# A change to a kernel

A Trainium2 kernel in Tile. Each change is traced through the code before it is run; then its result is given, and at the end why.

## The inputs

From the reference program:

~~~python
kernel_name = 'mk_cond_resid_d2_seqx_r2_08221c'
_drawn_inputs = setup_inputs
def setup_inputs(seed: int=0):
    np.random.seed(seed)
    _w = jnp.asarray
    def _rec_inputs():
        import jax
        import jax.numpy as jnp
        _rk = jax.random.key(seed)
        x = -0.0003929 + 0.9999 * jax.random.normal(jax.random.fold_in(_rk, 1), (4, 1024, 1024), jnp.float32)
        _lenS = 1024 - jax.random.randint(jax.random.fold_in(_rk, 7), (4,), 0, max(1, 1024 // 4) + 1, jnp.int32)
        _lenS2 = 1024 - jax.random.randint(jax.random.fold_in(_rk, 8), (4,), 0, max(1, 1024 // 4) + 1, jnp.int32)
        cond_2048 = 0.00782532 + 1.00527 * jax.random.normal(jax.random.fold_in(_rk, 11), (4, 1024), jnp.float32)
        return (x, cond_2048)
    x, cond_2048 = _rec_inputs()
    def _L0_cond_setup():
        import jax, jax.numpy as jnp
        import numpy as np
        HEADS = 16
        EPS = 1e-06
        def _rms_norm(x, g):
            xf = x.astype(jnp.float32)
            y = xf * jax.lax.rsqrt(jnp.mean(xf * xf, axis=-1, keepdims=True) + EPS)
            return y.astype(x.dtype) * g
        key = jax.random.key(seed)
        ks = jax.random.split(key, 6)
        b, n, dim, emb_dim = (4, 1024, 1024, 1024)
        d_head = dim // HEADS
        return {'x': jax.random.normal(ks[0], (b, n, dim), jnp.float32), 'emb': jax.random.normal(ks[1], (b, 1, emb_dim), jnp.float32), 'W_emb': jax.random.normal(ks[2], (emb_dim, 2 * dim), jnp.float32) * emb_dim ** (-0.5), 'b_emb': jnp.zeros((2 * dim,), jnp.float32), 'g_norm': jnp.ones((dim,), jnp.float32), 'W_qkv': jax.random.normal(ks[3], (dim, 3 * dim), jnp.float32) * dim ** (-0.5), 'g_q': jnp.ones((d_head,), jnp.float32), 'g_k': jnp.ones((d_head,), jnp.float32), 'W_out': jax.random.normal(ks[4], (dim, dim), jnp.float32) * dim ** (-0.5)}
    _L0_cond_all = _L0_cond_setup()
    _L0_cond_in = {k: v for k, v in _L0_cond_all.items() if k in ('W_emb', 'b_emb', 'g_norm', 'W_qkv', 'g_q', 'g_k', 'W_out')}
    del _L0_cond_all
    def _L1_cond_setup():
        import jax, jax.numpy as jnp
        import numpy as np
        key = jax.random.key(seed)
        k1, k2, k3 = jax.random.split(key, 3)
        B, L, D, K = (4, 2048, 1024, 4)
        x = jax.random.normal(k1, (B, L, D), dtype=jnp.float32)
        w = jax.random.normal(k2, (K, 1, D), dtype=jnp.float32) * 0.1
        b = jax.random.normal(k3, (D,), dtype=jnp.float32) * 0.1
        return {'x': x, 'w': w, 'b': b}
    _L1_cond_all = _L1_cond_setup()
    _L1_cond_in = {k: v for k, v in _L1_cond_all.items() if k in ('b',)}
    del _L1_cond_all
    return {'x': x, 'cond_2048': cond_2048, 'L0_cond_W_emb': _L0_cond_in['W_emb'], 'L0_cond_b_emb': _L0_cond_in['b_emb'], 'L0_cond_g_norm': _L0_cond_in['g_norm'], 'L0_cond_W_qkv': _L0_cond_in['W_qkv'], 'L0_cond_g_q': _L0_cond_in['g_q'], 'L0_cond_g_k': _L0_cond_in['g_k'], 'L0_cond_W_out': _L0_cond_in['W_out'], 'L1_cond_b': _L1_cond_in['b']}
def setup_inputs(seed=0):
    import zlib
    import numpy as np
    out = dict(_drawn_inputs(seed))
    spreads = {'L0_cond_b_emb': (0.0, 0.1),
     'L0_cond_g_norm': (1.0, 0.578),
     'L0_cond_g_q': (1.0, 0.6),
     'L0_cond_g_k': (1.0, 0.6)}
    factors = {}
    for name, (base, spread) in spreads.items():
        noise = np.random.default_rng([zlib.crc32(name.encode()), seed]).standard_normal(out[name].shape)
        drawn = base * np.exp(spread * noise) if base else spread * noise
        out[name] = jnp.asarray(drawn.astype(out[name].dtype))
    for name, factor in factors.items():
        out[name] = (out[name] * factor).astype(out[name].dtype)
    return out
~~~

## The kernel

This version passes the check below.

~~~python
import math
from contextlib import ExitStack
from itertools import accumulate
import concourse.bass as bass
import concourse.tile as tile
from concourse import mybir
from concourse.masks import make_identity
from concourse._compat import with_exitstack
F32 = mybir.dt.float32
AF = mybir.ActivationFunctionType
ALU = mybir.AluOpType
AX = mybir.AxisListType
P = 128
HEADS = 16
EPS = 1e-06
@with_exitstack
def kernel_body(
    ctx: ExitStack,
    tc: tile.TileContext,
    x: bass.AP,
    cond: bass.AP,
    w_emb: bass.AP,
    b_emb: bass.AP,
    g_norm: bass.AP,
    w_qkv: bass.AP,
    g_q: bass.AP,
    g_k: bass.AP,
    w_out: bass.AP,
    conv_b: bass.AP,
    out: bass.AP,
):
    nc = tc.nc
    B, N, DIM = x.shape
    D = DIM // HEADS
    NJ = DIM // P
    NT = N // P
    HN = N // 2
    HT = NT // 2
    TAPS = cond.shape[0]
    PAD = TAPS - 1
    W3 = 3 * P
    KH = NJ // 2
    assert 2 * D == P and HN == 512 and B == TAPS
    const = ctx.enter_context(tc.tile_pool(name="const", bufs=1))
    wpool = ctx.enter_context(tc.tile_pool(name="wpool", bufs=1))
    apool = ctx.enter_context(tc.tile_pool(name="apool", bufs=1))
    small = ctx.enter_context(tc.tile_pool(name="small", bufs=2))
    ps_s = ctx.enter_context(tc.tile_pool(name="ps_s", bufs=2, space=bass.MemoryType.PSUM))
    ps_m = ctx.enter_context(tc.tile_pool(name="ps_m", bufs=3, space=bass.MemoryType.PSUM))
    ps_a = ctx.enter_context(tc.tile_pool(name="ps_a", bufs=1, space=bass.MemoryType.PSUM))
    ctx.enter_context(tc.manual_schedule(engines={mybir.EngineType.PE}))
    turn = [0]
    def evacuate(dst, src):
        turn[0] ^= 1
        if turn[0]:
            nc.scalar.copy(dst, src)
        else:
            nc.vector.tensor_copy(dst, src)
    ident = const.tile([P, P], F32, name="ident")
    make_identity(nc, ident)
    ones = const.tile([P, D], F32, name="ones")
    nc.vector.memset(ones, 1.0)
    R_COND, R_G, R_CB, R_BE = 0, TAPS * NJ, (TAPS + 1) * NJ, (TAPS + 2) * NJ
    R_GQ = R_BE + 2 * NJ
    NR = R_GQ + 2
    rows = apool.tile([P, HN], F32, tag="junk", name="rows", bufs=1)[:NR, :P]
    nc.sync.dma_start(rows[R_COND:R_G, :], cond.rearrange("k (j p) -> (k j) p", p=P))
    nc.sync.dma_start(rows[R_G:R_CB, :], g_norm.rearrange("(j p) -> j p", p=P))
    nc.sync.dma_start(rows[R_CB:R_BE, :], conv_b.rearrange("(j p) -> j p", p=P))
    nc.sync.dma_start(rows[R_BE:R_GQ, :], b_emb.rearrange("(j p) -> j p", p=P))
    for i, g in enumerate((g_q, g_k)):
        for h in range(2):
            nc.sync.dma_start(rows[R_GQ + i : R_GQ + i + 1, h * D : (h + 1) * D], g.rearrange("(o d) -> o d", o=1))
    cols_ps = ps_m.tile([P, 512], F32, tag="m", name="cols_ps")
    nc.tensor.transpose(cols_ps[:, :NR], rows, ident[:NR, :NR])
    cols = const.tile([P, NR], F32, name="cols")
    nc.vector.tensor_copy(cols, cols_ps[:, :NR])
    condT = apool.tile([P, HN], F32, tag="rec", name="condT", bufs=1)
    condT = condT[:, : NJ * B].rearrange("p (j b) -> p j b", b=B)
    nc.vector.tensor_copy(condT, cols[:, R_COND:R_G].rearrange("p (b j) -> p j b", j=NJ))
    gqk = const.tile([P, 1], F32, name="gqk")
    nc.vector.scalar_tensor_tensor(
        gqk,
        cols[:, R_GQ : R_GQ + 1],
        1.0 / math.sqrt(D),
        cols[:, R_GQ + 1 : R_GQ + 2],
        ALU.mult,
        ALU.mult,
    )
    tap_self = const.tile([P, NJ], F32, name="tap_self")
    nc.vector.tensor_scalar_add(tap_self, cols[:, R_COND + PAD * NJ : R_G], 1.0)
    halo = const.tile([P, NJ, PAD], F32, name="halo")
    mod_sb = []
    for g in range(2):
        mod_ps = ps_s.tile([P, 2, HN], F32, tag="s", name=f"mod_ps_{g}")
        for k in range(NJ):
            we = apool.tile([P, 2, HN], F32, tag="sp", name=f"we_{g}_{k}", bufs=10)
            nc.sync.dma_start(
                we, w_emb[k * P : (k + 1) * P, g * DIM : (g + 1) * DIM].rearrange("p (h d) -> p h d", h=2)
            )
            for h in range(2):
                nc.tensor.matmul(
                    mod_ps[:B, h, :], condT[:, k, :], we[:, h, :], start=(k == 0), stop=(k == NJ - 1)
                )
        mod_sb.append(apool.tile([P, DIM], F32, tag=("mx", "sum")[g], name=f"mod_sb_{g}", bufs=1))
        evacuate(mod_sb[g][:B, :], mod_ps[:B].rearrange("p h d -> p (h d)"))
    modT_ps = ps_m.tile([P, 512], F32, tag="m", name="modT_ps")[:, : 2 * NJ * B]
    for c in range(2 * NJ):
        nc.tensor.transpose(
            modT_ps[:, c * B : (c + 1) * B], mod_sb[c // NJ][:B, c % NJ * P : (c % NJ + 1) * P], ident[:B, :B]
        )
    mod = const.tile([P, 2 * NJ, B], F32, name="mod")
    nc.vector.tensor_add(
        mod,
        modT_ps.rearrange("p (c b) -> p c b", b=B),
        cols[:, R_BE:R_GQ].unsqueeze(2).to_broadcast([P, 2 * NJ, B]),
    )
    gain = mod[:, :NJ, :]
    nc.vector.scalar_tensor_tensor(
        gain,
        mod[:, :NJ, :],
        1.0,
        cols[:, R_G:R_CB].unsqueeze(2).to_broadcast([P, NJ, B]),
        ALU.add,
        ALU.mult,
    )
    def rsqrt_(t):
        nc.scalar.activation(t, t, AF.Sqrt)
        nc.vector.reciprocal(t, t)
    class Quarter:
        def __init__(self, b, q):
            self.b, self.q = b, q
        def load(self):
            b, q = self.b, self.q
            ss = small.tile([P, 2, 2], F32, tag="ss", name=f"ss_{b}_{q}")
            rn = small.tile([P, 2], F32, tag="rn", name=f"rn_{b}_{q}")
            self.xt = {}
            for i in range(2):
                t0 = (2 * q + i) * P
                for g in range(2):
                    xt = apool.tile([P, HN], F32, tag="xt", name=f"xt_{b}_{q}_{i}_{g}", bufs=4)
                    nc.sync.dma_start(xt, x[b, t0 : t0 + P, g * HN : (g + 1) * HN])
                    sq = apool.tile([P, HN], F32, tag="junk", name=f"xsq_{b}_{q}_{i}_{g}", bufs=1)
                    nc.scalar.activation(sq, xt, AF.Square, accum_out=ss[:, i, g : g + 1])
                    self.xt[i, g] = xt
            nc.vector.tensor_add(rn, ss[:, :, 0], ss[:, :, 1])
            nc.vector.tensor_scalar(rn, rn, 1.0 / DIM, EPS, ALU.mult, ALU.add)
            rsqrt_(rn)
            for i in range(2):
                for g in range(2):
                    nc.vector.tensor_scalar_mul(self.xt[i, g], self.xt[i, g], rn[:, i : i + 1])
        def chunks(self, g):
            b, q = self.b, self.q
            if g == 0:
                self.xnT = apool.tile([P, NJ, 2 * P], F32, tag="xnT", name=f"xnT_{b}_{q}", bufs=4)
            tp = ps_m.tile([P, 2, 2 * P], F32, tag="m", name=f"xtp_{b}_{q}_{g}")
            for jj in range(2):
                j = 2 * g + jj
                for i in range(2):
                    nc.tensor.transpose(
                        tp[:, jj, i * P : (i + 1) * P],
                        self.xt[i, j // KH][:, j % KH * P : (j % KH + 1) * P],
                        ident,
                    )
            for jj in range(2):
                j = 2 * g + jj
                dst = self.xnT[:, j, :]
                s, t = gain[:, j, b : b + 1], mod[:, NJ + j, b : b + 1]
                if jj:
                    nc.scalar.activation(dst, tp[:, jj, :], AF.Identity, bias=t, scale=s)
                else:
                    nc.vector.tensor_scalar(dst, tp[:, jj, :], s, t, ALU.mult, ALU.add)
    class Pair:
        def __init__(self, b, c):
            self.b, self.c = b, c
            self.qk = {}
        def load(self):
            b, c = self.b, self.c
            self.w = []
            for kh in range(2):
                w = wpool.tile([P, KH, W3], F32, tag="w", name=f"w_{b}_{c}_{kh}", bufs=3)
                for s in range(3):
                    col = s * DIM + c * P
                    nc.sync.dma_start(
                        w[:, :, s * P : (s + 1) * P],
                        w_qkv[kh * HN : (kh + 1) * HN, col : col + P].rearrange("(k p) d -> p k d", p=P),
                    )
                self.w.append(w)
        def begin(self):
            b, c = self.b, self.c
            self.v = apool.tile([P, NT, P], F32, tag="v", name=f"v_{b}_{c}", bufs=3)
            self.qT, self.kT = {}, {}
        def project(self, t, kh):
            b, c = self.b, self.c
            if kh == 0:
                self.pm = ps_m.tile([P, 512], F32, tag="m", name=f"pqkv_{b}_{c}_{t}")
            pm = self.pm
            for k in range(kh * KH, (kh + 1) * KH):
                nc.tensor.matmul(
                    pm[:, :W3],
                    quarters[b, t // 2].xnT[:, k, t % 2 * P : (t % 2 + 1) * P],
                    self.w[k // KH][:, k % KH, :],
                    start=(k == 0),
                    stop=(k == NJ - 1),
                )
            if kh == 0:
                return
            g = t // HT
            if t % HT == 0:
                self.qk[g] = apool.tile([P, HT, 2 * P], F32, tag="qk", name=f"qk_{b}_{c}_{g}", bufs=2)
            nc.scalar.copy(self.qk[g][:, t % HT, :], pm[:, : 2 * P])
            nc.vector.tensor_copy(self.v[:, t, :], pm[:, 2 * P : W3])
            if t % HT == HT - 1:
                self.normalize(g)
        def normalize(self, g):
            b, c = self.b, self.c
            qk = self.qk[g].rearrange("p t (h d) -> p (t h) d", d=D)
            ms = small.tile([P, 4 * HT], F32, tag="ms", name=f"ms_{b}_{c}_{g}")
            for i in range(2):
                sq = apool.tile([P, 2 * HT, D], F32, tag="x", name=f"sq_{b}_{c}_{g}_{i}", bufs=6)
                nc.scalar.activation(sq, qk[:, 2 * HT * i : 2 * HT * (i + 1), :], AF.Square)
                nc.vector.tensor_reduce(ms[:, 2 * HT * i : 2 * HT * (i + 1)], sq, AX.X, ALU.add)
            nc.vector.tensor_scalar(ms, ms, 1.0 / D, EPS, ALU.mult, ALU.add)
            rsqrt_(ms)
            nc.vector.tensor_mul(qk, qk, ms.unsqueeze(2).to_broadcast([P, 4 * HT, D]))
        def transposes(self, g, s):
            b, c = self.b, self.c
            tp = ps_m.tile([P, HN], F32, tag="m", name=f"qkt_{b}_{c}_{g}_{s}")
            for i in range(HT):
                nc.tensor.transpose(
                    tp[:, i * P : (i + 1) * P], self.qk[g][:, i, s * P : (s + 1) * P], ident
                )
            tag = ("qT", "kT")[s]
            dst = apool.tile([P, HN], F32, tag=tag, name=f"{tag}_{b}_{c}_{g}", bufs=3)
            if s:
                nc.vector.tensor_scalar_mul(dst, tp, gqk)
            else:
                nc.scalar.copy(dst, tp)
            (self.qT, self.kT)[s][g] = dst
    class Unit:
        def __init__(self, pr, half):
            self.pr, self.half = pr, half
            self.name = f"{pr.b}_{pr.c}_{half}"
            self.sp = []
        def scores(self, kts):
            pr = self.pr
            for kt in kts:
                ps = ps_s.tile([P, 2, HN], F32, tag="s", name=f"s_{self.name}_{kt}")
                for h in range(2):
                    nc.tensor.matmul(
                        ps[:, h, :],
                        pr.kT[kt // HT][h * D : (h + 1) * D, kt % HT * P : (kt % HT + 1) * P],
                        pr.qT[self.half][h * D : (h + 1) * D, :],
                        start=True,
                        stop=True,
                    )
                sp = apool.tile([P, 2, HN], F32, tag="sp", name=f"sp_{self.name}_{kt}", bufs=10)
                nc.scalar.copy(sp, ps)
                self.sp.append(sp)
                if kt == 1:
                    self.mx = apool.tile([P, 2, HN], F32, tag="mx", name=f"mx_{self.name}", bufs=1)
                if kt:
                    nc.vector.tensor_max(self.mx, self.mx if kt > 1 else self.sp[0], sp)
        def maximum(self):
            tp = ps_s.tile([P, 2 * HT, P], F32, tag="s", name=f"mxt_{self.name}")
            mx = self.mx.rearrange("p h (t q) -> p (h t) q", q=P)
            for i in range(2 * HT):
                nc.tensor.transpose(tp[:, i, :], mx[:, i, :], ident)
            self.m = small.tile([P, 2 * HT], F32, tag="m", name=f"m_{self.name}")
            nc.vector.tensor_reduce(self.m, tp, AX.X, ALU.max)
        def broadcast(self):
            mb = ps_s.tile([P, 2 * HT, P], F32, tag="s", name=f"mb_{self.name}")
            for i in range(2 * HT):
                nc.tensor.transpose(mb[:, i, :], self.m[:, i : i + 1].to_broadcast([P, P]), ident)
            self.mb = mb.rearrange("p (h t) q -> p h (t q)", h=2)
            self.sum = apool.tile([P, 2, HN], F32, tag="sum", name=f"sum_{self.name}", bufs=1)
        def softmax(self, kts):
            for kt in kts:
                sp = self.sp[kt]
                nc.vector.tensor_sub(sp, sp, self.mb)
                nc.scalar.activation(sp, sp, AF.Exp)
                if kt:
                    nc.gpsimd.tensor_tensor(self.sum, self.sum if kt > 1 else self.sp[0], sp, ALU.add)
        def values(self, kts):
            if kts[0] == 0:
                self.pav = ps_a.tile([P, HN], F32, tag="a", name=f"pav_{self.name}")
            for kt in kts:
                for h in range(2):
                    nc.tensor.matmul(
                        self.pav[h * D : (h + 1) * D, :],
                        self.pr.v[:, kt, h * D : (h + 1) * D],
                        self.sp[kt][:, h, :],
                        start=(kt == 0),
                        stop=(kt == NT - 1),
                    )
        def finish(self):
            b, c = self.pr.b, self.pr.c
            tot = ps_m.tile([P, HN], F32, tag="m", name=f"tot_{self.name}")
            for h in range(2):
                nc.tensor.matmul(
                    tot[h * D : (h + 1) * D, :], ones, self.sum[:, h, :], start=True, stop=True
                )
            rec = apool.tile([P, HN], F32, tag="rec", name=f"rec_{self.name}", bufs=1)
            nc.vector.reciprocal(rec, tot)
            oT = apool.tile([P, HN], F32, tag="oT", name=f"oT_{self.name}", bufs=22)
            nc.vector.tensor_mul(oT, self.pav, rec)
            oTs[b, c, self.half] = oT
    class Out:
        def __init__(self, b, j, half):
            self.b, self.j, self.half = b, j, half
            self.name = f"{b}_{j}_{half}"
        def load(self):
            b, j, half = self.b, self.j, self.half
            js = slice(j * P, (j + 1) * P)
            self.xc = apool.tile([P, HT, P], F32, tag="x", name=f"xc_{self.name}", bufs=6)
            nc.sync.dma_start(
                self.xc, x[b, half * HN : (half + 1) * HN, js].rearrange("(t p) d -> p t d", p=P)
            )
            self.w = []
            for kh in range(2):
                w = wpool.tile([P, KH, P], F32, tag="wo", name=f"wo_{self.name}_{kh}", bufs=3)
                nc.sync.dma_start(w, w_out[kh * HN : (kh + 1) * HN, js].rearrange("(k p) d -> p k d", p=P))
                self.w.append(w)
            d = self.w[j // KH][:, j % KH, :]
            nc.vector.tensor_add(d, d, ident)
        def residual(self):
            xp = ps_m.tile([P, 512], F32, tag="m", name=f"xp_{self.name}")
            for i in range(HT):
                nc.tensor.transpose(xp[:, i * P : (i + 1) * P], self.xc[:, i, :], ident)
            self.x1 = apool.tile([P, PAD + HN], F32, tag="x1", name=f"x1_{self.name}", bufs=1)
            nc.scalar.copy(self.x1[:, PAD:], xp)
        def product(self, kh):
            b, j, half, x1 = self.b, self.j, self.half, self.x1
            if kh == 0:
                self.pm = ps_m.tile([P, 512], F32, tag="m", name=f"po_{self.name}")
            for k in range(kh * KH, (kh + 1) * KH):
                nc.tensor.matmul(
                    self.pm,
                    self.w[kh][:, k % KH, :],
                    oTs[b, k, half],
                    start=(k == 0),
                    stop=(k == NJ - 1),
                )
            if kh == 0:
                return
            if half:
                nc.vector.tensor_copy(x1[:, :PAD], halo[:, j, :])
            else:
                nc.vector.memset(x1[:, :PAD], 0.0)
            nc.vector.tensor_add(x1[:, PAD:], x1[:, PAD:], self.pm)
            self.y = apool.tile([P, HN], F32, tag="x", name=f"y_{self.name}", bufs=6)
            nc.scalar.activation(
                self.y,
                x1[:, PAD:],
                AF.Identity,
                bias=cols[:, R_CB + j : R_CB + j + 1],
                scale=tap_self[:, j : j + 1],
            )
            for k in range(PAD - 1, -1, -1):
                r = R_COND + k * NJ + j
                nc.vector.scalar_tensor_tensor(
                    self.y, x1[:, k : k + HN], cols[:, r : r + 1], self.y, ALU.mult, ALU.add
                )
            if half == 0:
                nc.vector.tensor_copy(halo[:, j, :], x1[:, HN : HN + PAD])
        def store(self):
            b, j, half = self.b, self.j, self.half
            tp = ps_m.tile([P, 512], F32, tag="m", name=f"otp_{self.name}")
            for i in range(HT):
                nc.tensor.transpose(
                    tp[:, i * P : (i + 1) * P], self.y[:, i * P : (i + 1) * P], ident
                )
            ot = apool.tile([P, HT, P], F32, tag="x", name=f"ot_{self.name}", bufs=6)
            evacuate(ot.rearrange("p t d -> p (t d)"), tp)
            nc.gpsimd.dma_start(
                out[b, half * HN : (half + 1) * HN, j * P : (j + 1) * P].rearrange("(t p) d -> p t d", p=P), ot
            )
    SHARES = (0.06, 0.15, 0.06, 0.17, 0.16, 0.40)
    LEAD = 3
    quarters, pairs, oTs, outs = {}, {}, {}, {}
    NB = 2 * NJ
    NTILES = B * NJ * NT
    def ahead(T):
        n, t = divmod(T, NT)
        b, c = divmod(n, NJ)
        pieces = []
        if t == 0:
            pairs[b, c] = Pair(b, c)
            pieces.append((0.0, pairs[b, c].load))
        if c == 0 and t % 2 == 0:
            quarters[b, t // 2] = Quarter(b, t // 2)
            pieces.append((0.0, quarters[b, t // 2].load))
        return pieces
    def tile(T):
        n, t = divmod(T, NT)
        b, c = divmod(n, NJ)
        pieces = []
        ends, te = divmod(T - LEAD, NT)
        if ends < 0 or te % HT != HT - 1:
            turns = {}
        else:
            pr = pairs[divmod(ends, NJ)]
            turns = {s: (0.45, lambda s=s: pr.transposes(te // HT, s)) for s in range(2)}
        if turns:
            pieces.append(turns[1])
        if T < NTILES:
            pr_ = pairs[b, c]
            if t == 0:
                pieces.append((0.0, pr_.begin))
            if c == 0 and t % 2 == 0:
                for g in range(4):
                    pieces.append((0.45, lambda g=g: quarters[b, t // 2].chunks(g)))
            pieces.append((2.6, lambda: pr_.project(t, 0)))
            if turns:
                pieces.append(turns[0])
            pieces.append((2.6, lambda: pr_.project(t, 1)))
        elif turns:
            pieces.append(turns[0])
        return pieces
    def out_load(m):
        if m < B * NB and m not in outs:
            b, i = divmod(m, NB)
            outs[m] = Out(b, i % NJ, i // NJ)
            outs[m].load()
    def out_pieces(m):
        return [
            (0.0, lambda: out_load(m)),
            (0.45, lambda: outs[m].residual()),
            (0.0, lambda: out_load(m + 1)),
            (3.5, lambda: outs[m].product(0)),
            (3.5, lambda: outs[m].product(1)),
        ]
    AHEAD = 2
    plan = [2, 1, 1, 1, 1, 1, 1, 1, 1, 1, 1, 1, 1, 1, 1, 0]
    last_plan = [2, 1, 1, 1, 1, 1, 1, 1, 1, 1, 0, 1, 0, 1, 2, 1]
    assert sum(plan) == NB and sum(last_plan) == NB and len(plan) == NB
    late = []
    def store():
        while late:
            late.pop(0)()
    def between(p):
        b, i = divmod(p, NB)
        slots = []
        for T in range(4 * p + NT + LEAD, 4 * p + NT + LEAD + 4):
            slots.append(tile(T) if T < NTILES + LEAD else [])
            if T + AHEAD < NTILES:
                slots[-1] += ahead(T + AHEAD)
        pl = last_plan if b == B - 1 else plan
        ks = range(sum(pl[:i]), sum(pl[: i + 1])) if b else ()
        slots[0].append((0.45, store))
        for a, k in enumerate(ks):
            m = (b - 1) * NB + k
            slots[a] += out_pieces(m)
            if a:
                slots[a].append((0.45, store))
            slots[a].append((0.0, lambda m=m: late.append(outs[m].store)))
        return [piece for slot in slots for piece in slot]
    def cut(pieces, shares):
        ends = list(accumulate(shares))
        total = sum(t for t, _ in pieces)
        stretches, done = [[] for _ in shares], 0.0
        for t, piece in pieces:
            at = (done + t / 2) / max(total, 1e-9) * ends[-1]
            stretches[next((i for i, e in enumerate(ends) if at < e), len(ends) - 1)].append((t, piece))
            done += t
        return stretches
    def run(pieces):
        for _, piece in pieces:
            piece()
    run(ahead(0))
    for T in range(NT + LEAD):
        run(tile(T))
        run(ahead(T + AHEAD))
    LAST = (B - 1) * NB
    own = []
    for m in range(LAST, LAST + NJ - 1):
        own += out_pieces(m) + [(0.45, store), (0.0, lambda m=m: late.append(outs[m].store))]
    last = None
    for p in range(B * NB):
        unit = Unit(pairs[divmod(p // 2, NJ)], p % 2)
        stretches = cut(between(p), SHARES)
        if p == B * NB - 1:
            stretches = cut(between(p), SHARES[:2]) + cut(own, SHARES[2:])
        stretches = iter(stretches)
        def fill():
            run(next(stretches))
        unit.scores((0, 1))
        if last is not None:
            last.values(range(0, HT))
        fill()
        unit.scores((2, 3))
        fill()
        unit.scores((4, 5))
        if last is not None:
            last.values(range(HT, NT))
            last.finish()
        fill()
        unit.scores((6, 7))
        fill()
        unit.maximum()
        fill()
        unit.broadcast()
        steps = [(0, 1), (2, 3), (4, 5), (6, 7)]
        for t, piece in [(1.0, lambda: None)] + next(stretches):
            piece()
            if t >= 1.0 and steps:
                unit.softmax(steps.pop(0))
        for kts in steps:
            unit.softmax(kts)
        last = unit
    last.values(range(NT))
    last.finish()
    for m in range(LAST + NJ - 1, B * NB):
        run(out_pieces(m))
        store()
        late.append(outs[m].store)
    store()
_INS = [
    "x",
    "cond_2048",
    "L0_cond_W_emb",
    "L0_cond_b_emb",
    "L0_cond_g_norm",
    "L0_cond_W_qkv",
    "L0_cond_g_q",
    "L0_cond_g_k",
    "L0_cond_W_out",
    "L1_cond_b",
]
_OUTS = [((4, 1024, 1024), "float32")]
def kernel(**inputs):
    import numpy as _np
    import concourse.bacc as _bacc
    import concourse.tile as _tile
    from concourse import mybir as _mybir
    from concourse.bass_utils import run_bass_kernel_spmd as _run
    nc = _bacc.Bacc("TRN2", target_bir_lowering=False, num_devices=1)
    arrays, args = {}, []
    for name in _INS:
        a = _np.ascontiguousarray(inputs[name])
        arrays[f"in_{name}_dram"] = a
        args.append(nc.dram_tensor(f"in_{name}_dram", a.shape, _mybir.dt.from_np(a.dtype), kind="ExternalInput").ap())
    for i, (shape, dtype) in enumerate(_OUTS):
        dt = _mybir.dt.from_np(_np.dtype(dtype))
        args.append(nc.dram_tensor(f"out_{i}_dram", shape, dt, kind="ExternalOutput").ap())
    with _tile.TileContext(nc) as tc:
        kernel_body(tc, *args)
    r = _run(nc, [arrays], core_ids=[0])
    return r.results[0]["out_0_dram"]
~~~

## The check

Each version is built for the chip and then run in the instruction-level simulator with its race detector on. The run must end, and the outputs must be finite and agree with the reference within bounds. A version can fail by a data race, a semaphore race, a deadlock, NaN or inf, wrong values, a read of memory that it has not written, or a refusal by the build. The simulator fills memory that was never written with NaN and refuses most reads of bytes that still belong to an earlier tile. Tile gives a tile its slot at its first write; tiles of one tag take their slots in the order in which the code first writes them, while other ready work may be reordered; a deadlock over slots is found when the kernel is built.

## Change 1, to the kernel above

~~~diff
--- before.py
+++ after.py
@@ -255,7 +255,8 @@
                         stop=True,
                     )
                 sp = apool.tile([P, 2, HN], F32, tag="sp", name=f"sp_{self.name}_{kt}", bufs=10)
-                nc.scalar.copy(sp, ps)
+                nc.scalar.copy(sp[:, 0, :], ps[:, 0, :])
+                nc.vector.tensor_copy(sp[:, 1, :], ps[:, 1, :])
                 self.sp.append(sp)
                 if kt == 1:
                     self.mx = apool.tile([P, 2, HN], F32, tag="mx", name=f"mx_{self.name}", bufs=1)
@@ -375,7 +376,7 @@
             nc.gpsimd.dma_start(
                 out[b, half * HN : (half + 1) * HN, j * P : (j + 1) * P].rearrange("(t p) d -> p t d", p=P), ot
             )
-    SHARES = (0.06, 0.15, 0.06, 0.17, 0.16, 0.40)
+    SHARES = (0.30, 0.12, 0.58)
     LEAD = 3
     quarters, pairs, oTs, outs = {}, {}, {}, {}
     NB = 2 * NJ
@@ -480,22 +481,14 @@
         unit = Unit(pairs[divmod(p // 2, NJ)], p % 2)
         stretches = cut(between(p), SHARES)
         if p == B * NB - 1:
-            stretches = cut(between(p), SHARES[:2]) + cut(own, SHARES[2:])
+            stretches = cut(between(p) + own, SHARES)
         stretches = iter(stretches)
         def fill():
             run(next(stretches))
-        unit.scores((0, 1))
+        unit.scores(range(NT))
         if last is not None:
-            last.values(range(0, HT))
-        fill()
-        unit.scores((2, 3))
-        fill()
-        unit.scores((4, 5))
-        if last is not None:
-            last.values(range(HT, NT))
+            last.values(range(NT))
             last.finish()
-        fill()
-        unit.scores((6, 7))
         fill()
         unit.maximum()
         fill()
~~~

### Trace

1. The diff, hunk by hunk.
 - `Unit.scores`: the one evacuation `nc.scalar.copy(sp, ps)` becomes a ScalarE copy of half 0 and a VectorE copy of half 1. It touches the `ps_s` tag "s" (2 bufs, each `[P, 2, 512]` F32, two banks) and the `apool` tag "sp" (10 bufs).
 - `SHARES`: six entries become three, summing to 1.00. It alters how many stretches `cut` returns.
 - Main loop, last unit: the two concatenated cuts become `cut(between(p) + own, SHARES)`.
 - Main loop, body: four `scores` calls with fills between them become `unit.scores(range(NT))`. The two `last.values` halves become `last.values(range(NT))`, placed after all eight scores and followed by `last.finish()`. Three fills go.

2. The split copy. The half `ps[:, 0, :]` is 512 fp32, which is 2 KiB, one bank; `ps[:, 1, :]` is the next bank. The Trainium skill's PSUM page says that two engines in one bank and quadrant collide, and that different banks run clean. ScalarE reads the first bank and VectorE the second, so they do not share one. Both engines may read PSUM and write SBUF. The halves of `sp` are disjoint and together cover the tile, so the whole tile is written before `tensor_max`, `tensor_sub` or the value matmuls read it. The release of `ps` now depends on two readers. This closes.

3. The number of stretches. Does any `next(stretches)` run dry? Calls per unit after the change: the fill after `last.finish()`, the fill after `unit.maximum()`, and the `next(stretches)` in the softmax loop. That is three, against three lists from `[[] for _ in shares]`. The ends are 0.30, 0.42 and 1.00, and an index that misses falls back to `len(ends) - 1`. No piece is lost and no StopIteration arises.

4. The data that eight scores need at once. `unit.scores(range(NT))` reads `pr.kT[0]`, `pr.kT[1]` and `pr.qT[half]` before any fill of this unit. For pair n, the second group's `turns` come at T = 8n + 7 + LEAD = 8n + 10. The prologue runs T = 0..10, covering pair 0. `between(2n-1)` runs T = 4(2n-1) + 11 .. 4(2n-1) + 14, that is 8n + 7 .. 8n + 10, covering pair n before unit 2n begins. Middle trip, n = 5: `between(9)` covers T = 47..50, and 50 is the wanted one. Every dictionary key exists.

5. `own` in the last unit. It uses m = 48..54 (B*NB = 64, LAST = 48), all half 0, so it reads `oTs[3, k, 0]` for k = 0..7. The last of these belongs to unit 62. At p = 63 `last.finish()` runs for unit 62 before the first fill, so the entry exists when a piece asks for it. `between(63)` has T = 263..266, at or past NTILES + LEAD = 259, so only output pieces precede `own`. Closed.

6. Slots of "sp", the first units. Tag "sp" has `bufs=10`; a unit takes eight. The earlier users are the 16 `we` tiles, whose matmuls stand in PE order before all scores, so those slots come free. At p = 0 `last` is None: unit 0 writes sp 0..7, and two slots remain. Its softmax then works in place, and its tiles stay live for `values`, whose reader is `self.sp[kt][:, h, :]`.

7. p = 1, by hand. Unit 0's eight tiles are still awaited by `last.values(range(NT))`, now written after `unit.scores(range(NT))`. Live count: 8 + new.
 - kt = 0: score matmuls into an "s" slot; sp takes slot nine.
 - kt = 1: score matmuls into the other "s" slot; sp takes slot ten.
 - kt = 2: the "s" slot of kt = 0 is free after both of its copies, so the matmuls run. The copies first-write a new sp tile, and none of the ten slots is free. They wait for a release of one of unit 0's tiles or of unit 1's own.
 - kt = 3: the "s" slot of kt = 1 is free, so the matmuls run; their copies also have no sp slot.
 - kt = 4: `ps` needs an "s" slot. The two are held by kt = 2 and kt = 3, whose copies have not run. The matmul cannot start.

8. Can one of the ten slots be released by anything else? Unit 1's sp 0 and 1 are read by its own `softmax` and by its `values` in the next trip, so they free later still. Unit 0's sp 0 has as last reader the matmul for kt = 0 in `last.values(range(NT))`. The ordinary readers (`tensor_max`, exp, the GpSimd add) do not end its life. So the only event that frees a slot is a PE matmul of unit 0's values.

9. Can that matmul go ahead of the blocked score matmul of kt = 4? The line `ctx.enter_context(tc.manual_schedule(engines={mybir.EngineType.PE}))` hands PE's order to the code, and the code puts scores kt = 4..7 before `values`. The Trainium skill's TensorE page says matmuls start and complete in program order, with only LDWEIGHTS pulled ahead, so the chip's reorder window does not help. The cycle is: PE score kt = 4 waits for an "s" slot; that slot waits for the copy of kt = 2; the copy waits for an "sp" slot; the slot waits for unit 0's value matmul; that matmul stands behind score kt = 4 on PE.

10. Comparison with the old order, to test the count. Formerly `scores((0, 1))` took 8 + 2 = 10 slots, then `last.values(range(0, HT))` freed four. `scores((2, 3))` and `scores((4, 5))` took those four, and `last.values(range(HT, NT))` freed four more for (6, 7). The ten buffers fit that interleaving exactly. The new order would have 16 sp tiles live at its peak.

11. Remaining places. `ps_a` has one buffer, and `values` over all eight in one call accumulates kt = 0 with `start` through kt = 7 with `stop`; the groups for h = 0 and 1 lie in different quadrants (partitions 0-63 and 64-127). `unit.maximum` and `broadcast` still come after the scores with the same tag "s". Nothing here fails earlier than unit 1.

12. Weighing. The split copy, the three shares and the last unit's merged cut all close. The certain fault is the slot cycle at p = 1: "sp" is exhausted at kt = 2, "s" at kt = 4, and PE's fixed order keeps the freeing matmuls behind. It is independent of timing, since a freer order for ScalarE, VectorE or GpSimd cannot supply a slot. The forecast is a deadlock over slots, found when the kernel is built, before any value is computed.

Verdict before the run: it deadlocks (chance of passing: 3 in 100).

### Result

The version deadlocked.

~~~text
DeadlockException: Deadlock detected!
Tile wo_0_1_0_1_4099 (needed by I-4100, InstDMACopy from kernel.py::323) is waiting for a slot of tag 'wo' of pool 'wpool' (bufs=3); all of that tag's slots are held by wo_0_0_0_0_4083, wo_0_0_0_1_4085, wo_0_1_0_0_4097.
Tile xt_1_1_0_0_3371 (needed by I-3372, InstDMACopy from kernel.py::142) is waiting for a slot of tag 'xt' of pool 'apool' (bufs=4); all of that tag's slots are held by xt_1_0_0_0_3169, xt_1_0_0_1_3173, xt_1_0_1_0_3177, xt_1_0_1_1_3181.
Tile w_0_2_1_781 (needed by I-782, InstDMACopy from kernel.py::184) is waiting for a slot of tag 'w' of pool 'wpool' (bufs=3); all of that tag's slots are held by w_0_1_0_528, w_0_1_1_532, w_0_2_0_777.
Tile sp_0_0_1_2_802 (needed by I-803, InstTensorCopy from kernel.py::258) is waiting for a slot of tag 'sp' of pool 'apool' (bufs=10); all of that tag's slots are held by sp_0_0_0_0_610, sp_0_0_0_1_616, sp_0_0_0_2_624, sp_0_0_0_3_631, sp_0_0_0_4_638, sp_0_0_0_5_645, sp_0_0_0_6_652, sp_0_0_0_7_659, sp_0_0_1_0_788, sp_0_0_1_1_794.
Tile s_0_0_1_4_813 (needed by I-814, InstMatmult from kernel.py::250) is waiting for a slot of tag 's' of pool 'ps_s' (bufs=2); all of that tag's slots are held by s_0_0_1_2_799, s_0_0_1_3_806.
If the tiles on a line above must be live at the same time, raise bufs= for their tag or give some of them another tag.
  line 539, in kernel: with _tile.TileContext(nc) as tc:
~~~

## Trying a fix

Steps 7 to 9 found this fault: sp_0_0_1_2 finds all ten sp slots held, s_0_0_1_4 finds both s slots held by kt 2 and 3, and unit 0's freeing value matmuls stand behind `unit.scores(range(NT))`. The values must be interleaved again.

~~~diff
--- before.py
+++ after.py
@@ -486,8 +486,12 @@
         def fill():
             run(next(stretches))
-        unit.scores(range(NT))
+        unit.scores((0, 1))
         if last is not None:
-            last.values(range(NT))
+            last.values(range(0, HT))
+        unit.scores(range(2, 6))
+        if last is not None:
+            last.values(range(HT, NT))
             last.finish()
+        unit.scores((6, 7))
         fill()
         unit.maximum()
~~~

Live sp tiles go 8, 10, 6, 10, 6, 8, within ten; split copies and three shares stay. SBUF was nearly full, so more sp buffers were no option. The remaining risk is oT: at p = 63 `last.finish()` now precedes the fill, wanting 8 + 15 = 23 of 22 slots. That VectorE write can wait, since PE reaches the last product of out 47 without it, which frees eight. A pass is likely. Chance of passing: 88 in 100.

The patched version passed the check.

The run confirms that freeing four "sp" slots before scores 2 to 5 and four more before 6 and 7 is enough, and that `oT` causes no deadlock; the patched version was not run on a chip. The patch cures the fault and gives up only the single calls for scores and values. "The values must be interleaved again" is too strong: by the count, `last.values(range(NT))` before all eight scores also frees the slots.

## Why change 1 failed

The rule comes from the code: `mybir.EngineType.PE` under `manual_schedule` keeps the written order on PE, so a matmul that frees a slot cannot pass a score that waits for one. Before the change, each half of `last.values` stood ahead of the scores that needed its four slots. The waits on "wo", "xt" and "w" are likely consequences.

On a chip. The build stops while the instructions are being ordered, so no program exists and nothing reaches a chip.

The trace in hindsight. Steps 7 to 9 decided it, and step 10's count of the old order gave the repair. Recounting the ranges in steps 3 to 5 (three stretches, T = 47..50 for `between(9)`, m = 48..54, T = 263..266 against 259) gives the same values. The first error is raised at `with _tile.TileContext(nc) as tc:`, on leaving the context, so `kernel_body` had run to its end: no key was missing (steps 4 and 5) and no `next(stretches)` ran dry (step 3). Step 2's bank separation was first simulated in the patched version, which keeps the split copies, the three shares and the merged last cut and passes with them together. Step 5's place for `last.finish()`, before the first fill, also stands there.

To carry over. When consumers that free a pool's slots are moved behind more producers on an engine whose order is fixed by hand, count the old and new live tiles against `bufs` and check whether the blocked producer stands ahead of the freeing consumer.
